# A change to a kernel

A Trainium2 kernel in raw Bass. Each change is traced through the code before it is run; then its result is given, and at the end why.

## The inputs

From the reference program:

~~~python
kernel_name = 'mk_xattn_ffn_d2_seqx_r4_82c9ed'
~~~

The reference program's inputs, by name, type and shape:

~~~text
x: float32 [16, 128, 512]
ctx_2048: float32 [16, 128, 512]
pos_BxS2: int32 [16, 128]
itok_BxS_4096_4607: int32 [16, 128]
L0_xattn_ln_w: float32 [512]
L0_xattn_ln_b: float32 [512]
L0_xattn_wq: float32 [2048, 512]
L0_xattn_wq_scale: float32 []
L0_xattn_q_in_scale: float32 [512]
L0_xattn_wqx: float32 [2048, 512]
L0_xattn_wqx_scale: float32 []
L0_xattn_qx_in_scale: float32 [512]
L0_xattn_wk: float32 [1024, 512]
L0_xattn_wk_scale: float32 []
L0_xattn_k_in_scale: float32 [512]
L0_xattn_wv: float32 [1024, 512]
L0_xattn_wv_scale: float32 []
L0_xattn_v_in_scale: float32 [512]
L0_xattn_w_kv_x: float32 [2048, 512]
L0_xattn_qln_w: float32 [128]
L0_xattn_qln_b: float32 [128]
L0_xattn_kln_w: float32 [128]
L0_xattn_kln_b: float32 [128]
L0_xattn_qxln_w: float32 [128]
L0_xattn_qxln_b: float32 [128]
L0_xattn_kxln_w: float32 [128]
L0_xattn_kxln_b: float32 [128]
L0_xattn_wproj: float32 [512, 4096]
L0_xattn_proj_w_scale: float32 []
L0_xattn_proj_in_scale: float32 []
L0_xattn_proj_smooth: float32 [4096]
L0_ffn_Wg: float32 [512, 8]
L0_ffn_w1: float32 [8, 512, 2048]
L0_ffn_w2: float32 [8, 2048, 512]
L1_xattn_Wq: float32 [2048, 512]
L1_xattn_Wk: float32 [512, 512]
L1_xattn_Wv: float32 [512, 512]
L1_xattn_Wo: float32 [512, 2048]
L1_xattn_q_norm_w: float32 [128]
L1_xattn_k_norm_w: float32 [128]
L1_ffn_router_w: float32 [8, 512]
L1_ffn_w1: float32 [8, 704, 512]
L1_ffn_w2: float32 [8, 512, 352]
~~~

## The kernel

This version passes the check below. Parts that the changes do not touch are left out, as marked.

~~~python
from contextlib import ExitStack
import numpy as np
import concourse.bass as bass
from concourse import mybir
ALU = mybir.AluOpType
ACT = mybir.ActivationFunctionType
AX_X = mybir.AxisListType.X
F32 = mybir.dt.float32
F16 = mybir.dt.float16
BF16 = mybir.dt.bfloat16
U16 = mybir.dt.uint16
U32 = mybir.dt.uint32
I32 = mybir.dt.int32
P = 128
B = 16
DM = 512
# ... lines 17 to 19 left out
E = 8
# ... lines 21 to 23 left out
PS = 1024.0
# ... lines 25 to 27 left out
        self.eng, self.sem, self.n = eng, sem, 0
    def add(self, ins):
        ins.then_inc(self.sem, 1)
        self.n += 1
# ... lines 32 to 34 left out
    def link(self, ins):
        self.add(ins)
        self.wait()
# ... lines 38 to 42 left out
class Space:
    def __init__(self, nc, ctx, tag):
        self.nc, self.ctx, self.tag, self.sems = nc, ctx, tag, []
    def sb(self, name, shape, dt):
        return self.ctx.enter_context(self.nc.sbuf_tensor(f"{self.tag}_{name}", shape, dt))
    def ps(self, name, shape, dt=F32):
        return self.ctx.enter_context(self.nc.psum_tensor(f"{self.tag}_{name}", shape, dt))
    def sem(self, name):
        self.sems.append(self.ctx.enter_context(self.nc.semaphore(f"{self.tag}_{name}")))
        return self.sems[-1]
# ... lines 53 to 87 left out
def run_pipeline(eng, plan, jobs, score_at, chain=None, unroll=1):
    def do(stage, b, k, q):
        if not (isinstance(b, int) and b < 0):
            stage(b, k) if unroll == 1 else stage(b, k, q % 2)
    def slot(b, t, q, inputs=True):
        for kind, off, stage in plan:
            if kind == "in":
                if inputs and off == t and not (isinstance(b, int) and b == B - 1):
                    do(stage, b + 1, 0, q + 1)
                elif inputs and off == t + jobs and not (isinstance(b, int) and b == 0):
                    do(stage, b, 0, q)
                continue
            for late in range(3):
                u = t + late * jobs - off
                if kind == "job" and 0 <= u < jobs:
                    do(stage, b - late, u, q + late)
                elif kind != "job" and u in score_at:
                    a = score_at.index(u)
                    if kind == "att" or a == len(score_at) - 1:
                        do(stage, b - late, a, q + late)
    for t in range(2 * jobs):
        for kind, off, stage in plan:
            if kind == "in" and off == t:
                do(stage, 0, 0, 0)
    for b in range(unroll):
        for t in range(jobs):
            slot(b, t, b)
    if chain:
        chain.clear()
    with eng.Fori(1, B // unroll - 1) as i:
        for q in range(unroll):
            for t in range(jobs):
                slot(i * unroll + q, t, q)
        if chain:
            chain.clear()
    for b in range(B - unroll, B):
        for t in range(jobs):
            slot(b, t, b)
    for t in range(jobs, score_at[-1] + max(off for _, off, _ in plan) + 1):
        slot(B - 1, t, B - 1, inputs=False)
def layer0_attention(nc, I, x1_dram, fill, spare):
    with ExitStack() as ctx:
# ... lines 130 to 135 left out
        ident = s.sb("ident", [P, P], F32)
# ... lines 137 to 172 left out
        nb = s.sb("nb", [P, 2, 4], F32)
        rs = s.sb("rs", [P, 2, 4], F32)
        ri = s.sb("ri", [P, 2, 4], F32)
        pr = s.sb("pr", [P, 2, DM], F32)
        pT = s.sb("pT", [P, 2, DM], F32)
        oy = s.sb("oy", [P, 2, DM], BF16)
        cq = s.sb("cq", [P, 2, 2, DM], F16)
        xres = s.sb("xres", [P, DM], F32)
        x1b = s.sb("x1b", [P, DM], F32)
        MMB = [s.ps(f"mm{i}", [P, DM]) for i in range(MM_BANKS)]
        SCB = s.ps("scb", [P, DM])
        QTB = s.ps("qtb", [P, DM])
        PTB = s.ps("ptb", [P, DM])
        OVB = s.ps("ovb", [P, DM])
        PRB = s.ps("prb", [P, DM])
        sem = {n: s.sem(n) for n in (
            "small", "ready", "wconv_act", "wconv_pool", "wconv_dve", "wx_hi", "gchain", "dchain", "achain",
            "x_in", "c_in", "x_stat", "x_scal", "x_norm", "x_tr", "x_t", "y_act", "y_pool", "xq", "xq_ok", "cx_hi", "cx_lo",
            "mm", "stat", "scal", "norm", "v_ok", "qtr", "q_ok",
            "score", "max", "exp", "rinv", "pnorm", "ptr", "p_ok", "pv", "oy", "cq", "proj",
            "xres", "x1", "out", "filled")}
        staged = [s.sem(f"staged{i}") for i in range(NSTAGE + LENT)]
        def at(k, per, b):
            return b * per + (k + 1)
# ... lines 197 to 204 left out
        before = [max((m for m in range(n) if buf[m] == x), default=None) for n, x in enumerate(buf)]
# ... lines 206 to 244 left out
        def _(sp):
            def x_load(b, k):
                if isinstance(b, int) and b == 0:
                    sp.dma_start(small[:], I["small"]).then_inc(sem["small"], 16)
                    sp.dma_start(ident[:], I["ident"]).then_inc(sem["small"], 16)
# ... lines 250 to 265 left out
            def residual(b, a):
# ... lines 267 to 269 left out
            def store(b, k):
# ... lines 271 to 282 left out
        def _(pe):
# ... lines 284 to 320 left out
                mm.then_inc(sem["mm"], 1)
# ... lines 322 to 335 left out
                    pe.wait_ge(sem["exp"], at(a - 1, NA, b))
# ... lines 337 to 340 left out
                mm.then_inc(sem["score"], 1)
            def p_transpose(b, a):
                pe.wait_ge(sem["pnorm"], at(a, NA, b))
                if not (isinstance(b, int) and b == 0 and a == 0):
                    pe.wait_ge(sem["p_ok"], at(a - 1, NA, b))
                if a in (0, NA - 1):
                    nxt = b + (2 if a == 0 else 3)
                    pe.wait_ge(sem["x_t"], min(nxt, B) if isinstance(b, int) else nxt)
                for i in range(4):
                    mm = pe.transpose(PTB[:, i * P:(i + 1) * P], pr[:, a % 2, i * P:(i + 1) * P], ident[:])
                mm.then_inc(sem["ptr"], 1)
            def pv(b, a):
# ... lines 353 to 361 left out
                mm.then_inc(sem["pv"], 1)
            def out_project(b, a):
# ... lines 364 to 373 left out
                mm.then_inc(sem["proj"], 1)
# ... lines 375 to 377 left out
        def _(dve):
# ... lines 379 to 425 left out
            def stats(b, t):
                if t in v_no:
                    return
                dve.wait_ge(sem["mm"], at(t, NJ, b))
# ... lines 430 to 444 left out
                dve.wait_ge(sem["score"], at(a, NA, b))
                dve.tensor_reduce(nb[:, a % 2, :], SCB[:].rearrange("p (h t) -> p h t", h=4), AX_X, ALU.max,
                                  negate=True).then_inc(sem["max"], 1)
            def row_scale(b, a):
                dve.wait_ge(sem["exp"], at(a, NA, b))
                dve.reciprocal(ri[:, a % 2, :], rs[:, a % 2, :]).then_inc(sem["rinv"], 1)
            def o_quant(b, a):
                dve.wait_ge(sem["pv"], at(a, NA, b))
# ... lines 453 to 461 left out
                    dve.wait_ge(sem["proj"], at(a - 4, NA, b))
# ... lines 463 to 465 left out
                dve.wait_ge(sem["proj"], at(NA - 1, NA, b))
                dve.wait_ge(sem["xres"], 16 * (b + 1))
# ... lines 468 to 476 left out
        def _(act):
# ... lines 478 to 487 left out
            def y_part(b, k):
# ... lines 489 to 491 left out
                for n in range(2, 4):
                    for c in range(KT):
                        ins = act.activation(y0[:, n, c, :], xn[:, c * P:(c + 1) * P], ACT.Identity,
# ... lines 495 to 499 left out
                    act.wait_ge(sem["mm"], at(JOBS.index("VX1"), NJ, b - 1))
# ... lines 501 to 505 left out
                    act.wait_ge(sem["mm"], at(t, NJ, b))
                    if not (isinstance(b, int) and b == 0):
                        act.wait_ge(sem["pv"], at(2 * i + 1 if i == 0 else {1: 5, 2: 3, 3: 7}[i], NA, b - 1))
# ... lines 509 to 511 left out
            def normalise(b, t):
# ... lines 513 to 519 left out
                for i in range(4):
                    ins = act.activation(nrm[:, n % 2, i * P:(i + 1) * P], src[:, i * P:(i + 1) * P], ACT.Identity,
                                         bias=sc_t[:, n % 2, 3, i:i + 1], scale=sc_t[:, n % 2, 2, i:i + 1])
                ins.then_inc(sem["norm"], 1)
            def q_keep(b, t):
# ... lines 525 to 530 left out
                if name in K_NAMES:
                    i = K_NAMES.index(name)
                    out = kT[:, i, :]
                    if not (isinstance(b, int) and b == 0):
                        act.wait_ge(sem["score"], at({0: 1, 1: 5, 2: 3, 3: 7}[i], NA, b - 1))
                else:
                    a = Q_NAMES.index(name)
                    out = qT[:, a % 4, :]
                    if not (isinstance(b, int) and b == 0 and a < 4):
                        act.wait_ge(sem["score"], at(a - 4, NA, b))
                act.activation(out, QTB[:], ACT.Identity, bias=hw[:, w + 1:w + 2],
                               scale=hw[:, w:w + 1]).then_inc(sem["q_ok"], 1)
            def exps(b, a):
                act.wait_ge(sem["max"], at(a, NA, b))
                if not (isinstance(b, int) and b == 0 and a < 2):
                    act.wait_ge(sem["ptr"], at(a - 2, NA, b))
                for i in range(4):
                    ins = act.activation(pr[:, a % 2, i * P:(i + 1) * P], SCB[:, i * P:(i + 1) * P], ACT.Exp,
                                         bias=nb[:, a % 2, i:i + 1], scale=1.0, accum_out=rs[:, a % 2, i:i + 1])
                ins.then_inc(sem["exp"], 1)
            def p_keep(b, a):
                act.wait_ge(sem["ptr"], at(a, NA, b))
                if not (isinstance(b, int) and b == 0 and a < 2):
                    act.wait_ge(sem["pv"], at(a - 2, NA, b))
                act.activation(pT[:, a % 2, :], PTB[:], ACT.Copy).then_inc(sem["p_ok"], 1)
# ... lines 556 to 569 left out
        def _(pool):
            ch = Chain(pool, sem["gchain"])
            pool.wait_ge(sem["ready"], 1)
            def x_scale(b, k):
# ... lines 574 to 578 left out
                half = mhalf[:, 0:1]
# ... lines 580 to 587 left out
            def ctx_low(b, k):
                pool.wait_ge(sem["cx_hi"], b + 1)
                pool.tensor_tensor(cx_lo[:], cx[:], cx_hi[:], ALU.subtract).then_inc(sem["cx_lo"], 1)
            def y_part_of(n):
                def y_part(b, k):
# ... lines 593 to 596 left out
                    for c in range(KT):
                        ins = pool.tensor_scalar(y0[:, n, c, :], xn[:, c * P:(c + 1) * P], wsc[:, n, c:c + 1],
                                                 bsc[:, n, c:c + 1], ALU.mult, ALU.add)
                        ch.add(ins) if c < KT - 1 else ins.then_inc(sem["y_pool"], 1)
# ... lines 601 to 614 left out
                        pool.wait_ge(sem["mm"], at(last_use, NJ, b - 1))
# ... lines 616 to 636 left out
            def pnorm(b, a):
                pool.wait_ge(sem["rinv"], at(a, NA, b))
                p = pr[:, a % 2, :].rearrange("p (h t) -> p h t", h=4)
                pool.tensor_tensor(p, p, ri[:, a % 2, :].unsqueeze(2).to_broadcast([P, 4, P]), ALU.mult)\
                    .then_inc(sem["pnorm"], 1)
# ... lines 642 to 677 left out
def norm_route(nc, I, tag, x_dram, router, disp, expert_of_tile, tile_oh, scat, layer):
    with ExitStack() as ctx:
        s = Space(nc, ctx, tag)
        layer1 = expert_of_tile is not None
        ident = s.sb("ident", [P, P], F32)
# ... lines 683 to 690 left out
        half = s.sb("half", [P, 4], F32)
# ... lines 692 to 752 left out
        def _(dve):
            ch = Chain(dve, dchain)
            ch.add(dve.memset(half[:, 0:2], -0.5))
            dve.sem_inc(lg_free, 2)
# ... lines 757 to 760 left out
            def stats(b, q):
# ... lines 762 to 776 left out
            if layer1:
                score = lg
            else:
                ch.link(dve.tensor_reduce(cols[:, 0, :], lg[:], AX_X, ALU.max))
                tt(t1[:], lg[:], over_b(0), ALU.subtract).then_inc(exp_in, 1)
# ... lines 782 to 785 left out
                score = pb
# ... lines 787 to 801 left out
            if layer1:
                tt(cols[:, 0, :], cols[:, 5, :], cols[:, 3, :], ALU.subtract).then_inc(exp_in, 1)
# ... lines 804 to 810 left out
                cnt, whole, end = seg[:, 0, 0:E], seg[:, 1, 0:E], seg[:, 2, :]
# ... lines 812 to 842 left out
        def _(act):
            def normalise(b, q):
                act.wait_ge(scal, b + 3)
                act.wait_ge(xn_free, b + 1)
                act.activation(xn[:, q, :], xb[:, bass.ds(b, 1), :].rearrange("p o d -> p (o d)"), ACT.Identity,
                               bias=sc[:, q, 3:4], scale=sc[:, q, 1:2]).then_inc(xn_ok, 1)
            def keep_transposed(b, q):
                act.wait_ge(xtr, b + 1)
                act.activation(xT[:, q, :, :].rearrange("p k t -> p (k t)"), TR[q][:], ACT.Copy).then_inc(xT_ok, 1)
# ... lines 852 to 858 left out
        def _(pool):
            ch = Chain(pool, gchain)
            pool.sem_inc(scal, 2)
            pool.sem_inc(xn_free, 2)
# ... lines 863 to 885 left out
def copy_out(nc, x_dram, out):
    with ExitStack() as ctx:
        s = Space(nc, ctx, "co")
        done = s.sem("done")
# ... lines 890 to 893 left out
        def _(sp):
            for n in range(2):
                sp.dma_start(dst[n * rows:(n + 1) * rows, :], x_dram[n * rows:(n + 1) * rows, :]).then_inc(done, 16)
            sp.wait_ge(done, 64)
        @block.scalar
        def _(act):
            for n in range(2, 4):
                act.dma_start(dst[n * rows:(n + 1) * rows, :], x_dram[n * rows:(n + 1) * rows, :]).then_inc(done, 16)
            act.wait_ge(done, 64)
JOBS1 = ["KC", "KD", "Q0", "VC", "Q1", "VD", "Q2", "Q3"]
NJ1 = len(JOBS1)
NORM1 = [t for t, j in enumerate(JOBS1) if j[0] != "V"]
V1 = [t for t, j in enumerate(JOBS1) if j[0] == "V"]
NN1, NV1, NA1 = len(NORM1), len(V1), 4
SCORE1 = [6, 8, 10, 12]
# ... lines 909 to 928 left out
def layer0_experts(nc, I, disp, x_dram, added, w, wo, sincos, w1_dram, w2_dram):
    with ExitStack() as ctx:
        s = Space(nc, ctx, "e0")
        ident = s.sb("ident", [P, P], F32)
# ... lines 933 to 950 left out
        H = HD // 2
# ... lines 952 to 958 left out
        Y = [s.ps(f"y{n}", [P, DM]) for n in range(TPE)]
# ... lines 960 to 1002 left out
        def _(sp):
# ... lines 1004 to 1025 left out
            sp.dma_start(ident[:], I["ident"]).then_inc(cin, 16)
# ... lines 1027 to 1032 left out
        def _(pe):
            pe.sem_inc(y_done, 2)
# ... lines 1035 to 1040 left out
            def hidden(e, c, last):
# ... lines 1042 to 1047 left out
                for dst, a, b, done, free in ((HA[c % 2][:], 0, WIDE, ha, ha_free), (HC[:, 0:REST], WIDE, CAP, hc, hc_free)):
# ... lines 1049 to 1057 left out
                    mm.then_inc(done, 1)
# ... lines 1059 to 1085 left out
        def _(act):
            act.sem_inc(ya_ok, 1)
            act.sem_inc(y_free, 1)
            for n in range(2):
                act.sem_inc(part_out[n], 32)
            def convert1(e, m):
# ... lines 1092 to 1095 left out
                act.activation(w1[0][:, m % 2, :, :], st1[:, m % 2, :, :], ACT.Copy, scale=WS).then_inc(w1_hi, 1)
# ... lines 1097 to 1103 left out
            def tile_high(e, j, src, dst):
                act.wait_ge(xtr, TPE * e + j + 1)
                act.activation(dst[0][:, :, j * P:(j + 1) * P], src[:].rearrange("p (k t) -> p k t", k=KT), ACT.Copy)\
                   .then_inc(x_hi, 1)
            def part_high(e, n):
                act.wait_ge(part_in[n % 2], 16 * (NPAIR // 2 * e + n // 2 + 1))
                act.wait_ge(part_out[n % 2], 32 * (NPAIR // 2 * e + n // 2 + 1))
                act.activation(part(cv[0], n), part(st4, n), ACT.Copy, scale=WS).then_inc(part_hi, 1)
            def part_store(e, n):
                act.wait_ge(part_lo, NPAIR * e + n + 3)
                for half in range(2):
                    act.dma_start(part_target(e, n, half), part(cv[half], n)).then_inc(part_out[n % 2], 16)
            def columns(e):
                act.wait_ge(x_hi, TPE * (e + 1))
                act.activation(xe[0][:], xc[0][:], ACT.Copy).then_inc(xe_hi, 1)
# ... lines 1119 to 1122 left out
            def unit_high(n):
                act.wait_ge(staged[n % 2], 16 * (n // 2 + 1))
                act.activation(target1(w, wo, UNITS1[n], 0), st3[:, n % 2, :, :], ACT.Copy, scale=WS).then_inc(u_hi, 1)
            def body(e, last):
# ... lines 1127 to 1152 left out
                for i in range(3, TPE):
                    ins = act.activation(yb[:, i, :], Y[i][:], ACT.Copy, scale=g_now[:, i:i + 1])
                ins.then_inc(ya_ok, 1)
# ... lines 1156 to 1158 left out
            act.sem_inc(xe_hi, 1)
# ... lines 1160 to 1165 left out
        def _(dve):
            ch = Chain(dve, dchain)
            dve.sem_inc(w1_ok, 2)
            dve.sem_inc(ha_free, 2)
            dve.sem_inc(hc_free, 1)
            dve.sem_inc(yv_ok, 1)
            dve.sem_inc(part_lo, 2)
            def convert1(e, m):
                dve.wait_ge(w1_hi, e * NPAIR + m + 1)
                dve.scalar_tensor_tensor(out=w1[1][:, m % 2, :, :], in0=st1[:, m % 2, :, :], scalar=WS,
                                         in1=w1[0][:, m % 2, :, :], op0=ALU.mult, op1=ALU.subtract).then_inc(w1_ok, 1)
            def split(e, c):
                g = e * FC + c
                for src, a, b, hi, free in ((HA[c % 2][:], 0, WIDE, ha_hi, ha_free),
                                            (HC[:, 0:REST], WIDE, CAP, hc_hi, hc_free)):
                    dve.wait_ge(hi, g + 1)
                    dve.scalar_tensor_tensor(out=ht[1][:, c % 2, a:b], in0=src, scalar=0.0,
                                             in1=ht[0][:, c % 2, a:b], op0=ALU.max, op1=ALU.subtract).then_inc(free, 1)
            def tile_low(e, j, src, dst):
# ... lines 1185 to 1193 left out
                dve.tensor_tensor(dst[1][:, :, at], src[:].rearrange("p (k t) -> p k t", k=KT), dst[0][:, :, at],
                                  ALU.subtract).then_inc(x_lo, 1)
# ... lines 1196 to 1198 left out
            def part_low(e, n):
                dve.wait_ge(part_hi, NPAIR * e + n + 1)
                dve.scalar_tensor_tensor(out=part(cv[1], n), in0=part(st4, n), scalar=WS, in1=part(cv[0], n),
                                         op0=ALU.mult, op1=ALU.subtract).then_inc(part_lo, 1)
            def unit_low(n):
                dve.wait_ge(u_hi, n + 1)
                dve.scalar_tensor_tensor(out=target1(w, wo, UNITS1[n], 1), in0=st3[:, n % 2, :, :], scalar=WS,
                                         in1=target1(w, wo, UNITS1[n], 0), op0=ALU.mult, op1=ALU.subtract)\
                   .then_inc(u_ok, 1)
            def angles(c):
# ... lines 1209 to 1223 left out
                if c == 3:
                    ch.link(ts(turn[:], turn[:], 1.5 * 2.0 ** 23, None, ALU.subtract))
# ... lines 1226 to 1237 left out
            def body(e, last):
# ... lines 1239 to 1258 left out
                for i in range(3):
                    ins = dve.tensor_scalar(yb[:, i, :], Y[i][:], g_now[:, i:i + 1], None, ALU.mult)
                ins.then_inc(yv_ok, 1)
# ... lines 1262 to 1265 left out
            dve.sem_inc(xe_lo, 1)
# ... lines 1267 to 1271 left out
        def _(pool):
            ch = Chain(pool, gchain)
            pool.sem_inc(w2_ok, 2)
            def convert2(e, m):
# ... lines 1276 to 1282 left out
                pool.tensor_tensor(lo, src, hi, ALU.subtract).then_inc(w2_ok, 1)
# ... lines 1284 to 1291 left out
            def body(e, last):
                for c in range(FC):
                    conversions(lambda e, m: None, convert2, e, c, last)
                    if not first(e):
                        if c == 1:
                            add_rows(e - 1)
                        if c == 5:
                            pool.wait_ge(added, 16 * TPE * e)
                            pool.sem_inc(y_free, 1)
# ... lines 1301 to 1309 left out
def layer1_attention(nc, I, x2_dram, x3_dram, w, wo, sincos):
    with ExitStack() as ctx:
        s = Space(nc, ctx, "a1")
        SCALE = float(HD) ** -0.5
        H = HD // 2
        ident = s.sb("ident", [P, P], F32)
        nw = s.sb("nw", [P, 4, HD], F32)
        half = s.sb("half", [P, 8], F32)
        xt = s.sb("xt", [P, DM], F32)
        cx = s.sb("cx", [P, KT, P], F32)
        src_hi = s.sb("src_hi", [P, 2, 2, KT, P], F16)
        src_lo = s.sb("src_lo", [P, 2, 2, KT, P], F16)
# ... lines 1322 to 1324 left out
        xn = s.sb("xn", [P, DM], F32)
        tabs = s.sb("tabs", [P, 2, 3, 2, HD], F32)
        st = s.sb("st", [P, 2, 4, 6], F32)
        mv = s.sb("mv", [P, 2, 4, 2], F32)
        sc = s.sb("sc", [P, 2, 3, 4], F32)
        r1 = s.sb("r1", [P, 2, 4, HD], F32)
        r2 = s.sb("r2", [P, 2, 4, HD], F32)
        nrm = s.sb("nrm", [P, 2, DM], F32)
# ... lines 1333 to 1340 stand in the diff
        x3b = s.sb("x3b", [P, DM], F32)
# ... lines 1342 to 1355 stand in the diff
            return isinstance(b, int) and b == 0 and k < below
        norm_no = {t: n for n, t in enumerate(NORM1)}
        v_no = {t: n for n, t in enumerate(V1)}
        w_slot = [W_NAMES.index(j if j in W_NAMES else j[0]) for j in JOBS1]
        block = s.block()
        @block.sync
        def _(sp):
            def x_load(b, k, q):
                if is0(b):
                    for dst, src in ((ident[:], I["ident"]), (nw[:], I["norm_w1"])):
                        sp.dma_start(dst, src).then_inc(sem["small"], 16)
                else:
                    sp.wait_ge(sem["x_norm"], b)
                    sp.wait_ge(sem["c_lo"], b)
                sp.dma_start(xt[:], x2_dram[b, :, :]).then_inc(sem["x_in"], 16)
                sp.dma_start(cx[:], I["ctxT"][b, :, :].rearrange("(k p) t -> p k t", p=P)).then_inc(sem["c_in"], 16)
            def residual(b, a, q):
                sp.wait_ge(sem["x3"], b + 1)
                sp.dma_start(xres[:], x2_dram[b, :, :]).then_inc(sem["xres"], 16)
# ... lines 1375 to 1387 stand in the diff
                pe.matmul(out, lhs[0], rhs[0], start=first, stop=False)
                pe.matmul(out, lhs[0], rhs[1], start=False, stop=False)
                return pe.matmul(out, lhs[1], rhs[0], start=False, stop=last)
            def x_transpose(b, k, q):
                pe.wait_ge(sem["x_norm"], b + 1)
                if is0(b):
                    pe.wait_ge(sem["small"], 32)
                else:
                    pe.wait_ge(sem["qlo"], at(2, NN1, b - 1))
                for c in range(KT):
                    mm = pe.transpose(QTB[:, c * P:(c + 1) * P], xn[:, c * P:(c + 1) * P], ident[:])
                mm.then_inc(sem["x_tr"], 1)
            def project(b, t, q):
                if not is0(b, t, 2):
                    bb, tt = (b, t - 2) if t >= 2 else (b - 1, t - 2 + NJ1)
                    if tt in norm_no:
                        pe.wait_ge(sem["rot"], at(norm_no[tt], NN1, bb))
                    else:
                        pe.wait_ge(sem["vlo"], at(v_no[tt], NV1, bb))
# ... lines 1407 to 1411 left out
                mm.then_inc(sem["mm"], 1)
            def q_transpose(b, t, q):
# ... lines 1414 to 1417 left out
                if not is0(b, n, 1):
# ... lines 1419 to 1422 left out
                for i in range(4):
                    mm = pe.transpose(QTB[:, i * P:(i + 1) * P], nrm[:, n % 2, i * P:(i + 1) * P], ident[:])
                mm.then_inc(sem["qtr"], 1)
            def scores(b, a, q):
                pe.wait_ge(sem["qlo"], at(2 + a, NN1, b))
                if not is0(b, a, 1):
                    pe.wait_ge(sem["exp"], at(a - 1, NA1, b))
                for i in range(4):
# ... lines 1431 to 1445 stand in the diff
                                  c == 0, c == 1)
                mm.then_inc(sem["pv"], 1)
            def out_project(b, a, q):
                if a == 0:
                    pe.wait_ge(sem["x3"], b + 1)
                pe.wait_ge(sem["olo"], at(a, NA1, b) + 1)
                for i in range(4):
                    mm = products(PRB[:], [o[:, a % 2, i * P:(i + 1) * P] for o in oT],
# ... lines 1454 to 1468 stand in the diff
            def x_stats(b, k, q):
                dve.wait_ge(sem["x_in"], 16 * (b + 1))
                if not is0(b):
                    dve.wait_ge(sem["x_norm"], b)
                ch.link(dve.bn_stats(xst[:], xt[:]))
                dve.bn_aggr(xmv[:], xst[:]).then_inc(sem["x_stat"], 1)
            def x_low(b, k, q):
                dve.wait_ge(sem["x_hi"], b + 1)
                dve.tensor_tensor(src_lo[:, q, 1, :, :].rearrange("p k t -> p (k t)"), QTB[:],
                                  src_hi[:, q, 1, :, :].rearrange("p k t -> p (k t)"), ALU.subtract)\
                   .then_inc(sem["x_lo"], 1)
            def v_low(b, t, q):
                if t in v_no:
                    n = v_no[t]
                    dve.wait_ge(sem["vhi"], at(n, NV1, b))
                    dve.scalar_tensor_tensor(out=v[1][:, q, n, :], in0=MMB[t % 2][:], scalar=1.0 / WS,
                                             in1=v[0][:, q, n, :], op0=ALU.mult, op1=ALU.subtract)\
                       .then_inc(sem["vlo"], 1)
            def stats(b, t, q):
# ... lines 1488 to 1490 left out
                dve.wait_ge(sem["mm"], at(t, NJ1, b))
                job, n = norm_no[t], norm_no[t] % 2
                if not is0(b, job, 2):
                    dve.wait_ge(sem["norm"], at(job - 2, NN1, b))
# ... lines 1495 to 1498 left out
                for i in range(4):
                    ins = dve.bn_aggr(mv[:, n, i, :], st[:, n, i, :])
                    ch.add(ins) if i < 3 else ins.then_inc(sem["stat"], 1)
                tab = {0: 1, 1: 2}.get(job, 0)
# ... lines 1503 to 1505 left out
                for half_, (a, o) in enumerate(((0, H), (H, 0))):
                    ins = dve.tensor_tensor(r2[:, n, :, a:a + H], x4[:, :, o:o + H],
                                            tabs[:, q, tab, 1, a:a + H].unsqueeze(1).to_broadcast([P, 4, H]), ALU.mult)
                    ch.add(ins) if half_ == 0 else ins.then_inc(sem["rot"], 1)
            def q_low(b, t, q):
# ... lines 1511 to 1515 left out
                if n < 2:
                    hi, lo = (k[:, q, :, n, :] for k in kT)
                    src = QTB[:].rearrange("p (h t) -> p h t", h=4)
                else:
                    hi, lo = (x[:, n - 2, :] for x in qT)
                dve.tensor_tensor(lo, src, hi, ALU.subtract).then_inc(sem["qlo"], 1)
            def smax(b, a, q):
# ... lines 1523 to 1539 stand in the diff
                                         in1=oT[0][:, a % 2, :], op0=ALU.mult, op1=ALU.subtract)\
                   .then_inc(sem["olo"], 1)
            def final(b, k, q):
                dve.wait_ge(sem["proj"], at(NA1 - 1, NA1, b) + 2)
                dve.wait_ge(sem["xres"], 16 * (b + 1))
                dve.wait_ge(sem["out"], 16 * b + 16)
# ... lines 1546 to 1553 stand in the diff
            act.wait_ge(sem["ready"], 1)
            def x_norm(b, k, q):
                act.wait_ge(sem["x_scal"], b + 1)
                if not is0(b):
                    act.wait_ge(sem["x_tr"], b)
                act.activation(xn[:], xt[:], ACT.Identity, bias=xsc[:, 3:4], scale=xsc[:, 1:2])\
                   .then_inc(sem["x_norm"], 1)
            def x_high(b, k, q):
                act.wait_ge(sem["x_tr"], b + 1)
                if not (isinstance(b, int) and b < 2):
                    act.wait_ge(sem["mm"], at(NJ1 - 1, NJ1, b - 2))
                act.activation(src_hi[:, q, 1, :, :].rearrange("p k t -> p (k t)"), QTB[:], ACT.Copy)\
                   .then_inc(sem["x_hi"], 1)
            def c_high(b, k, q):
                act.wait_ge(sem["c_in"], 16 * (b + 1))
                if not (isinstance(b, int) and b < 2):
                    act.wait_ge(sem["mm"], at(JOBS1.index("VC"), NJ1, b - 2))
                act.activation(src_hi[:, q, 0, :, :], cx[:], ACT.Copy).then_inc(sem["c_hi"], 1)
            def v_high(b, t, q):
                if t in v_no:
                    act.wait_ge(sem["mm"], at(t, NJ1, b))
                    if not (isinstance(b, int) and b < 2):
                        act.wait_ge(sem["pv"], at(NA1 - 1, NA1, b - 2) + 2)
                    act.activation(v[0][:, q, v_no[t], :], MMB[t % 2][:], ACT.Copy, scale=1.0 / WS)\
                       .then_inc(sem["vhi"], 1)
            def normalise(b, t, q):
                if t in v_no:
                    return
                job, n = norm_no[t], norm_no[t] % 2
                act.wait_ge(sem["rsum"], at(job, NN1, b))
                if not is0(b, job, 2):
                    act.wait_ge(sem["qtr"], at(job - 2, NN1, b))
                for i in range(4):
                    ins = act.activation(nrm[:, n, i * P:(i + 1) * P], r1[:, n, i, :], ACT.Copy,
                                         scale=sc[:, n, 2, i:i + 1])
                ins.then_inc(sem["norm"], 1)
            def q_high(b, t, q):
# ... lines 1591 to 1594 left out
                if n < 2:
                    if not (isinstance(b, int) and b < 2):
                        act.wait_ge(sem["score"], at(NA1 - 1, NA1, b - 2) + 2)
                    act.activation(kT[0][:, q, :, n, :], QTB[:].rearrange("p (h t) -> p h t", h=4), ACT.Copy)\
                       .then_inc(sem["qhi"], 1)
                else:
                    if not (is0(b) and n < 4):
                        act.wait_ge(sem["score"], at(n - 2, NA1, b - 1) + 2)
# ... lines 1603 to 1625 stand in the diff
        @block.gpsimd
        def _(pool):
            ch = Chain(pool, sem["gchain"])
            pool.wait_ge(sem["ready"], 1)
            pool.wait_ge(sem["small"], 32)
            for kind in range(2):
                ch.link(pool.tensor_scalar(nw[:, 2 * kind + 1, 0:H], nw[:, 2 * kind + 1, 0:H], -1.0, None, ALU.mult))
            def x_scale(b, k, q):
                pool.wait_ge(sem["x_stat"], b + 1)
                c = [xsc[:, i:i + 1] for i in range(4)]
                ch.add(pool.tensor_tensor(c[2], xmv[:, 0:1], half[:, 4:5], ALU.mult))
                ch.link(pool.tensor_scalar(c[0], xmv[:, 1:2], 1e-5, None, ALU.add))
                ch.link(pool.tensor_tensor(c[1], c[0], half[:, 0:1], ALU.pow))
                pool.tensor_tensor(c[3], c[2], c[1], ALU.mult).then_inc(sem["x_scal"], 1)
            def c_low(b, k, q):
                pool.wait_ge(sem["c_hi"], b + 1)
                pool.tensor_tensor(src_lo[:, q, 0, :, :], cx[:], src_hi[:, q, 0, :, :], ALU.subtract)\
                    .then_inc(sem["c_lo"], 1)
            def tables(b, k, q):
                if not (isinstance(b, int) and b < 2):
                    pool.wait_ge(sem["rot"], at(NN1 - 1, NN1, b - 2))
                for n, (kind, which) in enumerate(((0, 1), (1, 0), (1, 1))):
                    for part in range(2):
                        f = sincos[:, 1 - part, bass.ds(b + which * B, 1), :].rearrange("p o h -> p (o h)")
                        ins = pool.tensor_tensor(tabs[:, q, n, part, :].rearrange("p (a h) -> p a h", a=2),
                                                 nw[:, 2 * kind + part, :].rearrange("p (a h) -> p a h", a=2),
                                                 f.unsqueeze(1).to_broadcast([P, 2, H]), ALU.mult)
                        ch.add(ins) if (n, part) != (2, 1) else ins.then_inc(sem["tabs"], 1)
            def scales(b, t, q):
                if t in v_no:
                    return
                job, n = norm_no[t], norm_no[t] % 2
                pool.wait_ge(sem["stat"], at(job, NN1, b))
                if not is0(b, job, 2):
                    pool.wait_ge(sem["norm"], at(job - 2, NN1, b))
# ... lines 1661 to 1665 left out
                ch.link(pool.tensor_tensor(c[1], c[0], half[:, 0:4], ALU.pow))
                pool.tensor_scalar(c[2], c[1], 1.0 / WS, None, ALU.mult).then_inc(sem["scal"], 1)
                pool.wait_ge(sem["rot"], at(job, NN1, b))
                pool.wait_ge(sem["scal"], at(job, NN1, b))
                pool.tensor_tensor(r1[:, n, :, :], r1[:, n, :, :], r2[:, n, :, :], ALU.add).then_inc(sem["rsum"], 1)
            run_pipeline(pool, [("job", 0, scales), ("in", 3, x_scale), ("in", 5, tables), ("in", 6, c_low)],
                         NJ1, SCORE1, ch, 2)
def layer1_experts(nc, I, disp, expert_of_tile, tile_oh, x_dram, added, w1_dram, w2_dram):
    with ExitStack() as ctx:
        s = Space(nc, ctx, "e1")
        w1 = [s.sb(f"w1{n}", [P, E, KT, 2, INTER], F16) for n in ("h", "l")]
        w2 = [s.sb(f"w2{n}", [P, E, IC, DM], F16) for n in ("h", "l")]
        ident = s.sb("ident", [P, P], F32)
# ... lines 1679 to 1683 left out
        xT = [s.sb(f"x{n}", [P, 2, KT, P], F16) for n in ("h", "l")]
        sg = s.sb("sg", [P, 2, INTER], F32)
        ac = s.sb("ac", [P, 2, IC * P], F32)
        aT = [s.sb(f"a{n}", [P, 2, IC, P], F16) for n in ("h", "l")]
        yb = s.sb("yb", [P, 2, DM], F32)
        XTB = s.ps("xtb", [P, DM])
        ATB = s.ps("atb", [P, IC * P])
        GB = [s.ps(f"g{n}", [P, INTER]) for n in range(2)]
        UB = [s.ps(f"u{n}", [P, INTER]) for n in range(2)]
        YB = [s.ps(f"y{n}", [P, DM]) for n in range(2)]
# ... lines 1694 to 1717 left out
        def _(sp):
            sp.dma_start(ident[:], I["ident"]).then_inc(cin, 16)
            for e in range(E):
                for half in range(2):
                    sp.dma_start(w1[half][:, e, :, :, :].rearrange("p k g f -> p (k g f)"),
                                 w1_dram[half][e].rearrange("p k f -> p (k f)")).then_inc(w_in[e], 16)
                    sp.dma_start(w2[half][:, e, :, :].rearrange("p c n -> p (c n)"),
                                 w2_dram[half][e].rearrange("p c n -> p (c n)")).then_inc(w_in[e], 16)
            for e in range(E):
                sp.wait_ge(w_in[e], 64)
                sp.sem_inc(w_ok, 1)
        @block.tensor
        def _(pe):
            pe.sem_inc(xtr, 2)
            pe.wait_ge(cin, 16)
            def x_transpose(i, q):
                pe.wait_ge(x_in[q], 8 * i + 16 - 8 * q)
                pe.wait_ge(xlo, i + 1)
                for c in range(KT):
                    mm = pe.transpose(XTB[:, c * P:(c + 1) * P], xb[:, q, c * P:(c + 1) * P], ident[:])
# ... lines 1738 to 1751 left out
            def a_transpose(i, q):
                pe.wait_ge(act_ok, i + 3)
                pe.wait_ge(alo, i + 1)
                for c in range(IC):
                    mm = pe.transpose(ATB[:, c * P:(c + 1) * P], ac[:, q, c * P:(c + 1) * P], ident[:])
# ... lines 1757 to 1770 left out
        def _(act):
            act.sem_inc(y_free, 1)
            def load(i, q):
                act.dma_start(xb[:, q, :], disp[bass.ds(i * P, P), :]).then_inc(x_in[q], 16)
            def x_high(i, q):
                act.wait_ge(xtr, i + 3)
                act.wait_ge(gu, i + 1)
                act.activation(xT[0][:, q, :, :].rearrange("p k t -> p (k t)"), XTB[:], ACT.Copy).then_inc(xhi, 1)
# ... lines 1779 to 1781 left out
            def silu_gate(i, q):
                act.wait_ge(gu, i + 3)
                act.wait_ge(act_ok, i + 1)
                act.activation(sg[:, q, :], GB[q][:], ACT.Silu, scale=1.0 / WS).then_inc(silu, 1)
            def a_high(i, q):
                act.wait_ge(atr, i + 1)
                act.wait_ge(yd, i + 1)
                act.activation(aT[0][:, q, :, :].rearrange("p c t -> p (c t)"), ATB[:], ACT.Copy).then_inc(ahi, 1)
            def y_evict(i, q):
                act.wait_ge(yd, i + 3)
                act.wait_ge(y_free, i + 1)
                act.activation(yb[:, q, :], YB[q][:], ACT.Copy, scale=1.0 / (WS * WS)).then_inc(yev, 1)
# ... lines 1794 to 1798 left out
        def _(dve):
            dve.sem_inc(xlo, 1)
            dve.sem_inc(act_ok, 2)
            dve.sem_inc(alo, 1)
            dve.sem_inc(meta, 2)
            dve.memset(ac[:], 0.0).then_inc(zero_ok, 1)
            dve.wait_ge(zero_ok, 1)
            def x_low(i, q):
                dve.wait_ge(xhi, i + 1)
                dve.tensor_tensor(xT[1][:, q, :, :].rearrange("p k t -> p (k t)"), XTB[:],
                                  xT[0][:, q, :, :].rearrange("p k t -> p (k t)"), ALU.subtract).then_inc(xlo, 1)
# ... lines 1810 to 1820 left out
            def a_low(i, q):
                dve.wait_ge(ahi, i + 1)
                dve.tensor_tensor(aT[1][:, q, :, :].rearrange("p c t -> p (c t)"), ATB[:],
                                  aT[0][:, q, :, :].rearrange("p c t -> p (c t)"), ALU.subtract).then_inc(alo, 1)
            pipeline(dve, [(2, x_low), (0, a_low), (1, gated)])
        @block.gpsimd
        def _(pool):
            pool.sem_inc(gu, 2)
            pool.sem_inc(yd, 2)
            pool.sem_inc(yev, 2)
            ch = Chain(pool, gchain)
            def add_rows(i, q):
# ... lines 1833 to 1837 left out
                pool.sem_inc(y_free, 1)
# ... lines 1839 to 1849 left out
def program(nc, I, outs):
    with ExitStack() as ctx:
# ... lines 1852 to 1855 left out
        def dram(name, shape, dt=F32):
            return nc.dram_tensor(name, shape, dt, kind="Internal").ap()
# ... lines 1858 to 1860 left out
        w1_dram = [dram(f"w1{n}", (E, P, KT, 2 * INTER), F16) for n in ("h", "l")]
        w2_dram = [dram(f"w2{n}", (E, P, IC, DM), F16) for n in ("h", "l")]
# ... lines 1863 to 1865 left out
        with ExitStack() as held:
            keep = Space(nc, held, "l1")
            w = [keep.sb(f"w{n}", [P, len(W_NAMES), KT, DM], F16) for n in ("h", "l")]
            wo = [keep.sb(f"wo{n}", [P, 16, DM], F16) for n in ("h", "l")]
# ... lines 1870 to 1875 left out
def kernel(**a):
# ... lines 1877 to 1898 left out
    arrays["ident"] = np.eye(P, dtype=np.float32)
# ... lines 1900 to 1920 left out
    ins, maps = {}, {}
    for n, v in arrays.items():
        maps["in_" + n] = v = np.ascontiguousarray(v)
        ins[n] = nc.dram_tensor("in_" + n, v.shape, mybir.dt.from_np(v.dtype), kind="ExternalInput").ap()
# ... lines 1925 to 1928 left out
~~~

## The check

Each version is built for the chip and then run in the instruction-level simulator with its race detector on. The run must end, and the outputs must be finite and agree with the reference within bounds. A version can fail by a data race, a semaphore race, a deadlock, NaN or inf, wrong values, a read of memory that it has not written, or a refusal by the build. The simulator fills memory that was never written with NaN and refuses most reads of bytes that still belong to an earlier tile. The race detector takes semaphore waits and drains, with what follows from them, as order. Queue order serves between TensorE's matmuls and transposes, except in the row-tile case below; on another engine it does not order a compute instruction's write after an earlier compute instruction's read, whatever the distance. It also counts as data races, when nothing orders them, two engines on one PSUM bank and 32-partition quadrant, reads included; two matmuls from different row tiles of one tiling mode into one bank and quadrant; and two Pool instructions in which different Q7 cores both read or both write the same 16 partitions, the cores being counted from each operand's start partition. A wait on an engine's compute instruction covers its earlier compute instructions. Most reads of SBUF or PSUM bytes last written under another tensor's name are refused, padding included.

## Change 1, to the kernel above

~~~diff
--- before.py
+++ after.py
@@ -1333,8 +1333,10 @@
         qT = [s.sb(f"q{n}", [P, 4, DM], F16) for n in ("h", "l")]
         kT = [s.sb(f"k{n}", [P, 2, 4, 2, P], F16) for n in ("h", "l")]
         v = [s.sb(f"v{n}", [P, 2, 2, DM], F16) for n in ("h", "l")]
-        mx, nb, rs, ri = (s.sb(n, [P, 4], F32) for n in ("mx", "nb", "rs", "ri"))
+        mx, nb, rs = (s.sb(n, [P, 4], F32) for n in ("mx", "nb", "rs"))
+        ri = s.sb("ri", [P, 2, 4], F32)
         pr = s.sb("pr", [P, 2, 4, KEYS], F32)
+        pq = [s.sb(f"pq{n}", [P, 2, 2, 4, P], F16) for n in ("h", "l")]
         pT = [s.sb(f"p{n}", [P, 2, 2, DM], F16) for n in ("h", "l")]
         oT = [s.sb(f"o{n}", [P, 2, DM], F16) for n in ("h", "l")]
         xres = s.sb("xres", [P, DM], F32)
@@ -1342,14 +1344,14 @@
         MMB = [s.ps(f"mm{n}", [P, DM]) for n in range(2)]
         QTB = s.ps("qtb", [P, DM])
         SCB = s.ps("scb", [P, 4, KEYS])
-        PTB = s.ps("ptb", [P, DM])
         OVB = s.ps("ovb", [P, DM])
         PRB = s.ps("prb", [P, DM])
         sem = {n: s.sem(n) for n in (
             "small", "ready", "dchain", "gchain", "x_in", "c_in", "x_stat", "x_scal", "x_norm", "x_tr",
             "x_hi", "x_lo", "c_hi", "c_lo", "tabs", "mm", "stat", "scal", "rot", "rsum", "norm", "qtr", "qhi", "qlo",
-            "vhi", "vlo", "score", "max", "exp", "pnorm", "ptr", "phi", "plo", "pv", "ohi", "olo", "proj", "xres",
+            "vhi", "vlo", "score", "max", "exp", "rinv", "phi", "plo", "turning", "pv", "ohi", "olo", "proj", "xres",
             "x3", "out")}
+        turned = [[s.sem(f"turned_{n}{i}") for i in range(2)] for n in ("h", "l")]
         def at(k, per, b):
             return b * per + (k + 1)
         def is0(b, k=0, below=1):
@@ -1375,13 +1377,21 @@
             def store(b, k, q):
                 sp.wait_ge(sem["x3"], b + 2)
                 sp.dma_start(x3_dram[b, :, :], x3b[:]).then_inc(sem["out"], 16)
-            run_pipeline(sp, [("end", 7, store), ("end", 2, residual), ("in", 1, x_load)],
+            def p_turn(b, a, q):
+                for half, done in ((0, "phi"), (1, "plo")):
+                    sp.wait_ge(sem[done], at(a, NA1, b))
+                    if half == 0:
+                        sp.wait_ge(sem["pv"], at(a - 2, NA1, b) + 2)
+                    sp.sem_inc(sem["turning"], 1)
+                    sp.dma_start_transpose(pT[half][:, a % 2, :, :].rearrange("p c (i t) -> p (c i) t", t=P),
+                                           pq[half][:, a % 2, :, :, :].rearrange("p c i t -> p (c i t)"))\
+                      .then_inc(turned[half][a % 2], 16)
+            run_pipeline(sp, [("att", 3, p_turn), ("end", 7, store), ("end", 2, residual), ("in", 1, x_load)],
                          NJ1, SCORE1, None, 2)
             sp.wait_ge(sem["out"], 16 * (B + 1))
         @block.tensor
         def _(pe):
             pe.sem_inc(sem["score"], 2)
-            pe.sem_inc(sem["ptr"], 1)
             pe.sem_inc(sem["pv"], 2)
             pe.sem_inc(sem["proj"], 2)
             def products(out, lhs, rhs, first, last):
@@ -1431,15 +1441,10 @@
                     mm = products(SCB[:, i, :], [x[:, a, i * P:(i + 1) * P] for x in qT],
                                   [k[:, q, a, :, :].rearrange("p c t -> p (c t)") for k in kT], True, True)
                 mm.then_inc(sem["score"], 1)
-            def p_transpose(b, a, c):
-                pe.wait_ge(sem["pnorm"], at(a, NA1, b))
-                pe.wait_ge(sem["plo"], at(2 * a + c - 1, 2 * NA1, b) + 1)
-                for i in range(4):
-                    mm = pe.transpose(PTB[:, i * P:(i + 1) * P], pr[:, a % 2, i, c * P:(c + 1) * P], ident[:])
-                mm.then_inc(sem["ptr"], 1)
             def pv(b, a, q):
                 pe.wait_ge(sem["vlo"], at(1, NV1, b))
-                pe.wait_ge(sem["plo"], at(2 * a + 1, 2 * NA1, b) + 1)
+                for half in range(2):
+                    pe.wait_ge(turned[half][a % 2], 16 * at(a // 2, NA1 // 2, b))
                 pe.wait_ge(sem["olo"], at(a - 1, NA1, b) + 1)
                 for c in range(2):
                     mm = products(OVB[:], [x[:, q, c, a * P:(a + 1) * P] for x in v], [p[:, a % 2, c, :] for p in pT],
@@ -1454,15 +1459,12 @@
                                   [x[:, 4 * a + i, :] for x in wo], a == 0 and i == 0, a == NA1 - 1 and i == 3)
                 mm.then_inc(sem["proj"], 1)
             run_pipeline(pe, [("job", 0, project), ("job", 2, q_transpose), ("in", 5, x_transpose), ("att", 0, scores),
-                              ("att", 5, pv), ("att", 6, out_project),
-                              ("att", 2, lambda b, a, q: p_transpose(b, a, 0)),
-                              ("att", 3, lambda b, a, q: p_transpose(b, a, 1))], NJ1, SCORE1, None, 2)
+                              ("att", 5, pv), ("att", 6, out_project)], NJ1, SCORE1, None, 2)
         @block.vector
         def _(dve):
             ch = Chain(dve, sem["dchain"])
             dve.sem_inc(sem["x3"], 1)
             dve.sem_inc(sem["olo"], 1)
-            dve.sem_inc(sem["plo"], 1)
             dve.sem_inc(sem["out"], 16)
             ch.link(dve.memset(half[:, 0:4], -0.5))
             dve.memset(half[:, 4:8], -1.0).then_inc(sem["ready"], 1)
@@ -1523,17 +1525,22 @@
                 dve.wait_ge(sem["score"], at(a, NA1, b) + 2)
                 ch.link(dve.tensor_reduce(mx[:], SCB[:], AX_X, ALU.max))
                 dve.tensor_scalar(nb[:], mx[:], -SCALE, None, ALU.mult).then_inc(sem["max"], 1)
-            def pnorm(b, a, q):
+            def row_scale(b, a, q):
                 dve.wait_ge(sem["exp"], at(a, NA1, b))
-                ch.link(dve.reciprocal(ri[:], rs[:]))
+                if not is0(b, a, 2):
+                    dve.wait_ge(sem["plo"], at(a - 2, NA1, b))
+                ch.link(dve.reciprocal(ri[:, a % 2, :], rs[:]))
+                dve.tensor_scalar(ri[:, a % 2, :], ri[:, a % 2, :], PS, None, ALU.mult).then_inc(sem["rinv"], 1)
+            def p_low(b, a, q):
+                dve.wait_ge(sem["phi"], at(a, NA1, b))
+                if not is0(b, a, 2):
+                    dve.wait_ge(turned[1][a % 2], 16 * at(a // 2 - 1, NA1 // 2, b))
                 for i in range(4):
-                    p = pr[:, a % 2, i, :]
-                    ins = dve.tensor_scalar(p, p, ri[:, i:i + 1], PS, ALU.mult, ALU.mult)
-                    ch.add(ins) if i < 3 else ins.then_inc(sem["pnorm"], 1)
-            def p_low(b, a, c):
-                dve.wait_ge(sem["phi"], at(2 * a + c, 2 * NA1, b))
-                dve.tensor_tensor(pT[1][:, a % 2, c, :], PTB[:], pT[0][:, a % 2, c, :], ALU.subtract)\
-                   .then_inc(sem["plo"], 1)
+                    ins = dve.scalar_tensor_tensor(out=pq[1][:, a % 2, :, i, :],
+                                                   in0=pr[:, a % 2, i, :].rearrange("p (c t) -> p c t", c=2),
+                                                   scalar=ri[:, a % 2, i:i + 1], in1=pq[0][:, a % 2, :, i, :],
+                                                   op0=ALU.mult, op1=ALU.subtract)
+                    ch.add(ins) if i < 3 else ins.then_inc(sem["plo"], 1)
             def o_low(b, a, q):
                 dve.wait_ge(sem["ohi"], at(a, NA1, b))
                 dve.scalar_tensor_tensor(out=oT[1][:, a % 2, :], in0=OVB[:], scalar=1.0 / PS,
@@ -1546,8 +1553,7 @@
                 dve.scalar_tensor_tensor(out=x3b[:], in0=PRB[:], scalar=1.0 / WS, in1=xres[:],
                                          op0=ALU.mult, op1=ALU.add).then_inc(sem["x3"], 1)
             run_pipeline(dve, [("job", 3, q_low), ("in", 6, x_low), ("att", 1, smax),
-                               ("att", 3, lambda b, a, q: p_low(b, a, 0)), ("att", 4, lambda b, a, q: p_low(b, a, 1)),
-                               ("att", 2, pnorm), ("job", 0, stats), ("job", 1, v_low), ("att", 5, o_low),
+                               ("att", 3, p_low), ("att", 2, row_scale), ("job", 0, stats), ("job", 1, v_low), ("att", 5, o_low),
                                ("end", 7, final), ("in", 3, x_stats)], NJ1, SCORE1, ch, 2)
         @block.scalar
         def _(act):
@@ -1603,23 +1609,27 @@
                     act.activation(qT[0][:, n - 2, :], QTB[:], ACT.Copy).then_inc(sem["qhi"], 1)
             def exps(b, a, q):
                 act.wait_ge(sem["max"], at(a, NA1, b))
+                if not is0(b, a, 2):
+                    act.wait_ge(sem["plo"], at(a - 2, NA1, b))
                 if not is0(b, a, 1):
-                    act.wait_ge(sem["ptr"], at(2 * a - 3, 2 * NA1, b) + 1)
-                if not is0(b, a, 1):
-                    act.wait_ge(sem["pnorm"], at(a - 1, NA1, b))
+                    act.wait_ge(sem["rinv"], at(a - 1, NA1, b))
                 for i in range(4):
                     ins = act.activation(pr[:, a % 2, i, :], SCB[:, i, :], ACT.Exp, bias=nb[:, i:i + 1],
                                          scale=SCALE, accum_out=rs[:, i:i + 1])
                 ins.then_inc(sem["exp"], 1)
-            def p_high(b, a, c):
-                act.wait_ge(sem["ptr"], at(2 * a + c, 2 * NA1, b) + 1)
-                act.wait_ge(sem["pv"], at(a - 2, NA1, b) + 2)
-                act.activation(pT[0][:, a % 2, c, :], PTB[:], ACT.Copy).then_inc(sem["phi"], 1)
+            def p_high(b, a, q):
+                act.wait_ge(sem["rinv"], at(a, NA1, b))
+                if not is0(b, a, 2):
+                    act.wait_ge(turned[0][a % 2], 16 * at(a // 2 - 1, NA1 // 2, b))
+                for i in range(4):
+                    ins = act.activation(pq[0][:, a % 2, :, i, :], pr[:, a % 2, i, :].rearrange("p (c t) -> p c t", c=2),
+                                         ACT.Copy, scale=ri[:, a % 2, i:i + 1])
+                ins.then_inc(sem["phi"], 1)
             def o_high(b, a, q):
                 act.wait_ge(sem["pv"], at(a, NA1, b) + 2)
                 act.wait_ge(sem["proj"], at(a - 2, NA1, b) + 2)
                 act.activation(oT[0][:, a % 2, :], OVB[:], ACT.Copy, scale=1.0 / PS).then_inc(sem["ohi"], 1)
-            run_pipeline(act, [("att", 3, lambda b, a, q: p_high(b, a, 0)), ("att", 4, lambda b, a, q: p_high(b, a, 1)),
+            run_pipeline(act, [("att", 2, p_high),
                                ("job", 1, normalise), ("in", 5, x_high), ("att", 1, exps), ("job", 2, q_high),
                                ("att", 5, o_high), ("job", 1, v_high), ("in", 4, x_norm),
                                ("in", 6, c_high)], NJ1, SCORE1, None, 2)
~~~

### Trace

**Step 1. The diff, hunk by hunk.**
- Buffers: `ri` becomes `[P, 2, 4]`. `pq` is new, two f16 tensors `[P, 2, 2, 4, P]`.
- PSUM: `PTB` goes.
- Semaphores: `pnorm` and `ptr` go. `rinv`, `turning` and four `turned[half][slot]` come.
- SP: `p_turn` is added at attention offset 3, with two DMA transposes from `pq` to `pT`.
- PE: both `p_transpose` stages go, and `pv` waits on `turned`.
- DVE: `pnorm` becomes `row_scale`. `p_low` now works from `pr`, `ri` and `pq[0]`. The initial increment of `plo` goes.
- ACT: `exps` waits on `plo` and `rinv`. `p_high` writes `pq[0]` from `pr` at offset 2.

**Step 2. Layout of the transpose.** `pq[half][:, a % 2, :, :, :]` flattens to `[128 queries, 2*4*128 = 1024]`, with column `(c*4+i)*128+t`. The destination `"p c (i t) -> p (c i) t"` is `[128, 8, 128]`, with strides 512 for c and 128 for i, so the merge is regular. Block n of the source, transposed, gives `pT[t, c, i*128+query]`. The old PE transposes put `pr[:, slot, i, c*P:(c+1)*P]` at exactly that place. The values agree.

**Step 3. Legality.** The Trainium skill's DMA page asks of a DMA transpose a 2-byte dtype, an SBUF destination, a partition count that is a multiple of 16, 32-byte alignment and an SP or ACT queue. F16, 128 partitions, slot strides of 2048 bytes and `sp` meet these. How the builder checks the 3-D destination form is not printed. On ACT, `ACT.Copy` with a pointer scale already appears in `normalise`. In the new `scalar_tensor_tensor`, `out`, `in0` and `in1` are all `[P, 2, 128]` in SBUF from partition 0, with an fp32 `[P,1]` scalar.

**Step 4. Can two transposing streams corrupt each other?** Both halves are issued from SP, which is one stream. The printed lines of this function show no other transposing DMA.

**Step 5. `turned` counts.** Slot `a % 2` receives two transposes per b. `16 * at(a // 2, 2, b)` is 16 for (0,0) and (0,1), 32 for (0,2), and 48 for (1,0). At b=15, a=3 it is 16*(30+2) = 512, the 32nd transpose.
Could two DMAs on one semaphore mix their partial counts? `p_turn(a)` waits `sem["pv"], at(a - 2, NA1, b) + 2`, and `pv(a-2)` itself waited for both halves of a-2. The earlier count is therefore complete before the next DMA starts, which rules out the mixing.

**Step 6. `pT` overwrite.** The wait on `pv` is written only under `half == 0`. SP runs in order and holds at that wait, so the half 1 DMA is issued after it too. For a=0 and a=1 at b=0 the targets are 1 and 2, met by `pe.sem_inc(sem["pv"], 2)`. For a=2 the target is 3, so `pv(0)` must finish. The last matmul carries the increment and covers the earlier ones.

**Step 7. `pq` overwrite.** `p_high(a)` rewrites `pq[0][a%2]`, whose readers are the transpose of a-2 and `p_low(a-2)`. It waits `turned[0][a % 2], 16 * at(a // 2 - 1, ...)`: 16 for (0,2), and 32 for (1,0), the count after (0,2). For `p_low(a-2)`, the earlier `exps(a)` on ACT waited `plo` of a-2, and `rinv(a)` implies it as well. `p_low(a)` rewrites `pq[1]` after `turned[1]`, by the same arithmetic. Its own readers on SP waited for `phi` and `plo`.

**Step 8. `pr`.** `exps(a)` overwrites what `p_high(a-2)` on ACT and `p_low(a-2)` on DVE read. ACT queue order alone would not cover the first. `plo(a-2)` follows `phi(a-2)` through `dve.wait_ge(sem["phi"], ...)`, so one wait covers both. `p_high(a)` reads `pr` and `ri` after `rinv(a)`, which follows `exp(a)`. Each tensor is written before it is first read.

**Step 9. `rs`, `ri`, `nb`, `mx`.** `rs` is single: `exps(a)` waits `rinv(a-1)`, after the reciprocal that reads it. `ri[a%2]` is rewritten after `plo(a-2)`, which lies after both readers. The reciprocal is linked before the in-place multiply by `PS`. `nb` is rewritten after `score(a)`, which waited `exp(a-1)`. `mx` follows the same path, since `exp(a-1)` waited for `max(a-1)`.

**Step 10. Removed waits.** `plo` and `phi` now count once per a, and every printed user has `at(a, NA1, b)` with no offset, matching the removed `sem_inc`. `scores` keeps `exp(a-1)` and `qlo`. `OVB` keeps `olo(a-1)`. `PRB` keeps `x3`. `v` reuse still waits on `pv` of b-2. None of these leaned on `ptr` or `pnorm`.

**Step 11. Do the engines lock up?** Slots relative to b are: `exps` 7+2a, `row_scale` 8+2a, `p_high` 8+2a, `p_low` 9+2a, `p_turn` 9+2a, `pv` 11+2a.
- `p_high(a)` waits for `row_scale(a)` in the same slot. DVE first meets `q_low` there, whose `q_high` is one slot earlier on ACT, and `x_low`, whose `x_high` is also one slot earlier. No loop arises.
- `exps(a)` at 7+2a needs `rinv(a-1)` at 6+2a and `plo(a-2)` at 5+2a.
- `p_turn(a)` needs `pv(a-2)` at 7+2a.
- On SP at t=1, `p_turn(b-1,0)` precedes `x_load(b+1)`. DVE's `p_low(b-1,0)` is also at t=1, before `x_stats(b+1)` at t=3.
- At t=3, `p_turn(b-1,1)` precedes `store(b-2)`. Its `p_low` precedes `final(b-2)` on DVE.
- At the tail, `p_turn(15,3)` is at slot 15 and `pv(15,3)` at 17, inside the printed ranges.

**Step 12. `turning` and the chain.** `turning` is incremented 128 times and never waited on in the printed lines, so no wait can be met wrongly. `p_low` adds three increments to `dchain` as `pnorm` did, and `row_scale` links once. The body of `Chain.clear` is left out.

**Step 13. Space and values.** `pq` adds 8 KiB per partition. The printed tensors of this phase come to about 80 KiB before it, and `wo` takes 32 KiB. `w` at six names would be 48 KiB, though that list is unseen. The total is under 208 KiB. PSUM drops from eight banks to seven, if `KEYS` is 256. Scaled probabilities are at most 1024, which f16 holds, and the high/low split is unchanged in form.

**Step 14. Forecast.** No fault was reached. The riskiest new access is the transpose DMA writing `pT` while PE may still read the slot. `sp.wait_ge(sem["pv"], at(a - 2, NA1, b) + 2)` closes it. What remains is whether the build and simulator accept the 3-D SBUF-to-SBUF transpose. The forecast is a pass.

Verdict before the run: it passes the check (chance of passing: 78 in 100).

### Result

The version passed the check. It also gave the right result on a Trainium2 chip.

## Why change 1 passed

A near version failed with a data race:

~~~text
RaceCondition: Single-core race (core 0)
WRITE(a1_ri) without proper synchronization with prior op READ(a1_ri) which is DVE instruction #3458, but this WRITE is only synchronized with DVE instructions through #3457.
[cut]
~~~

From that version to this one (the hunks that bear on the fault; 2 others are left out):

~~~diff
--- before.py
+++ after.py
@@ -1334,5 +1334,6 @@
         kT = [s.sb(f"k{n}", [P, 2, 4, 2, P], F16) for n in ("h", "l")]
         v = [s.sb(f"v{n}", [P, 2, 2, DM], F16) for n in ("h", "l")]
-        mx, nb, rs, ri = (s.sb(n, [P, 4], F32) for n in ("mx", "nb", "rs", "ri"))
+        mx, nb, rs = (s.sb(n, [P, 4], F32) for n in ("mx", "nb", "rs"))
+        ri = s.sb("ri", [P, 2, 4], F32)
         pr = s.sb("pr", [P, 2, 4, KEYS], F32)
         pq = [s.sb(f"pq{n}", [P, 2, 2, 4, P], F16) for n in ("h", "l")]
@@ -1526,8 +1528,8 @@
             def row_scale(b, a, q):
                 dve.wait_ge(sem["exp"], at(a, NA1, b))
-                if not is0(b, a, 1):
-                    dve.wait_ge(sem["phi"], at(a - 1, NA1, b))
-                ch.link(dve.reciprocal(ri[:], rs[:]))
-                dve.tensor_scalar(ri[:], ri[:], PS, None, ALU.mult).then_inc(sem["rinv"], 1)
+                if not is0(b, a, 2):
+                    dve.wait_ge(sem["plo"], at(a - 2, NA1, b))
+                ch.link(dve.reciprocal(ri[:, a % 2, :], rs[:]))
+                dve.tensor_scalar(ri[:, a % 2, :], ri[:, a % 2, :], PS, None, ALU.mult).then_inc(sem["rinv"], 1)
             def p_low(b, a, q):
                 dve.wait_ge(sem["phi"], at(a, NA1, b))
@@ -1537,5 +1539,5 @@
                     ins = dve.scalar_tensor_tensor(out=pq[1][:, a % 2, :, i, :],
                                                    in0=pr[:, a % 2, i, :].rearrange("p (c t) -> p c t", c=2),
-                                                   scalar=ri[:, i:i + 1], in1=pq[0][:, a % 2, :, i, :],
+                                                   scalar=ri[:, a % 2, i:i + 1], in1=pq[0][:, a % 2, :, i, :],
                                                    op0=ALU.mult, op1=ALU.subtract)
                     ch.add(ins) if i < 3 else ins.then_inc(sem["plo"], 1)
@@ -1622,5 +1624,5 @@
                 for i in range(4):
                     ins = act.activation(pq[0][:, a % 2, :, i, :], pr[:, a % 2, i, :].rearrange("p (c t) -> p c t", c=2),
-                                         ACT.Copy, scale=ri[:, i:i + 1])
+                                         ACT.Copy, scale=ri[:, a % 2, i:i + 1])
                 ins.then_inc(sem["phi"], 1)
             def o_high(b, a, q):
~~~

The easiest break is `ri`. It is written by `row_scale` and read by two engines: `p_high` on ACT and `p_low` on DVE. The new `ri` has two slots, and `dve.wait_ge(sem["plo"], at(a - 2, NA1, b))` holds each rewrite. `plo` is raised by the last of `p_low`'s four instructions, and it follows `phi`, so one wait covers both readers.

The near version had one `ri` and, beside `exp`, waited only `phi` of a-1. That covers `p_high(a-1)` but says nothing of `p_low(a-1)`, which itself starts after `phi`. The message names `WRITE(a1_ri)` against a DVE read #3458, ordered only through #3457. Likely #3457 is `smax(a)`'s `tensor_scalar`, which `max`, `exps` and the `exp` wait carry back to DVE. #3458 is then likely the first `scalar_tensor_tensor` of `p_low(a-1)`, next in DVE's plan order, and the write `row_scale(a)`'s reciprocal.

The deciding rule is the check's: outside TensorE, queue order does not order a compute instruction's write after an earlier compute instruction's read. The kernel before the change rewrote its single `ri` too. There `exps` waited `pnorm` of a-1, and the reciprocal waited `exp`.

The trace in hindsight. Step 9 decided it: "`ri[a%2]` is rewritten after `plo(a-2)`, which lies after both readers" is exactly what the near version lacked.

Step 10 is false in "every printed user has `at(a, NA1, b)` with no offset". `exps` and `row_scale` wait `plo` with `at(a - 2, NA1, b)`. The counts still hold, because `is0(b, a, 2)` skips the first two.

The other numbers recount: 512 for the last `turned`, 128 `turning` increments, 8 KiB for `pq`, eight PSUM banks to seven.

Step 3 left the 3-D transpose form open, and the pass settles it. Step 13 guessed `KEYS` and the length of `W_NAMES`; step 12 left `Chain.clear` unseen.

Step 14 named `pT` as riskiest; that wait holds, but the near run broke at `ri`.

To carry over. When a per-partition scalar buffer gains a second reader on the engine that rewrites it, check that the rewrite follows an explicit drain or a wait that covers this reader, on a semaphore raised by it or by a later compute instruction of its engine or on what follows from one, and not only a wait on a semaphore that this reader itself waits for.
